# A change to a kernel

A Trainium2 kernel in raw Bass. Each change is traced through the code before it is run; then its result is given, and at the end why.

## The inputs

The reference program's inputs, by name, type and shape:

~~~text
L0_attn_x: float32 [8, 512, 128]
L0_attn_Wq: float32 [128, 128]
L0_attn_bq: float32 [128]
L0_attn_Wk: float32 [128, 128]
L0_attn_bk: float32 [128]
L0_attn_Wv: float32 [128, 128]
L0_attn_bv: float32 [128]
L0_attn_Wo: float32 [128, 128]
L0_attn_bo: float32 [128]
L0_ffn_W1: float32 [8, 128, 512]
L0_ffn_b1: float32 [8, 512]
L0_ffn_W2: float32 [8, 512, 128]
L0_ffn_b2: float32 [8, 128]
L0_ffn_Wr: float32 [128, 8]
L0_ffn_br: float32 [8]
L1_attn_Wq: float32 [128, 128]
L1_attn_Wk: float32 [128, 128]
L1_attn_Wv: float32 [128, 128]
L1_attn_Wo: float32 [128, 128]
L1_ffn_router_w: float32 [16, 128]
L1_ffn_router_b: float32 [16]
L1_ffn_w1: float32 [16, 128, 512]
L1_ffn_b1: float32 [16, 512]
L1_ffn_w2: float32 [16, 512, 128]
L1_ffn_b2: float32 [16, 128]
~~~

## The kernel

This version passes the check below. Parts that the changes do not touch are left out, as marked.

~~~python
from contextlib import ExitStack
import concourse.bass as bass
import numpy as np
from concourse import mybir
ALU = mybir.AluOpType
ACT = mybir.ActivationFunctionType
F32 = mybir.dt.float32
BF16 = mybir.dt.bfloat16
I32 = mybir.dt.int32
U32 = mybir.dt.uint32
AX_X = mybir.AxisListType.X
P = 128
D = 128
BATCHES, SEQ = 8, 512
TOKENS = BATCHES * SEQ
NT = TOKENS // P
GT = SEQ // P
NG = NT // GT
HEADS = 16
HD = D // HEADS
DFF = 512
FC = DFF // P
LN_EPS = 1e-5
CAPACITY = -(-5 * TOKENS * 2 // (4 * 16))
E0, S0 = 8, 2
# ... lines 26 to 30 left out
REGION = TOKENS + S0 * P
SPARE = MOE[0]["tiles"] * S0 * P - PAIRS
ROW = D + 1
TAG = 65536.0
NEG = -3.0e38
WROW = FC * P + FC * D + FC + D
FFN0, ATTN, FFN1, LINATTN = range(4)
SUBLAYERS = [FFN0, ATTN, FFN0, FFN1, LINATTN, FFN1]
PARTS = 3
# ... lines 40 to 43 left out
HALF = 64
GROUPS = NG * 4
QK_RING = 4
HI_RING = 3
AHEAD = 2
XCHUNKS = 4
RING = 4
PAIR = 2
def constant_layout():
    at, out = 0, {}
    for name, n in [("ident", P), ("before", P), ("ones", P), ("tokid", NT), ("eoff", E1),
                    ("region", E1), ("jtab", 16), ("tile", MOE[0]["tiles"]),
# ... lines 56 to 92 left out
    at, out = 0, {}
# ... lines 94 to 97 left out
def build(nc, x_in, cst_in, w_in, ex0_in, ex1_in, out):
# ... lines 99 to 102 left out
    with ctx:
        def sb(name, shape, dt=F32):
            return ctx.enter_context(nc.sbuf_tensor(name, shape, dt))
        def sem(name):
            return ctx.enter_context(nc.semaphore(name))
        X = sb("X", [P, NT, D])
        CST = sb("CST", [P, CN])
        WT = sb("WT", [P, WN])
        BST = sb("BST", [P, NT, 6])
        LN = sb("LN", [P, 12, NT])
        MEAN, RSTD = LN[:, 0, :], LN[:, 1, :]
        YC = sb("YC", [P, 2, 2, GT, D])
        GATE = sb("GATE", [P, 2, NT])
        XS = sb("XS", [P, 2, GT, D])
        XT = sb("XT", [P, 2, SEQ])
        PS = ctx.enter_context(nc.psum_tensor("PS", [P, 8 * 512], F32))
        def bank(n, a=0, b=512):
            return PS[:, 512 * n + a:512 * n + b]
        def cst(name):
            a, n = CL[name]
            return CST[:, a:a + n]
        def wt(name):
            a, n = WL[name]
            return WT[:, a:a + n]
        ident = cst("ident")
        ARENA = 157 * 256 + 128
        arena = sb("arena", [P, ARENA])
        class Carver:
            def __init__(self):
                self.at = 0
            def __call__(self, shape, dt=F32, rows=P):
# ... lines 134 to 138 left out
                self.at += n
                if dt != F32:
                    v = v.bitcast(dt)
                names = "abcde"[:len(shape)]
                if len(shape) > 1:
                    v = v.rearrange(f"p ({' '.join(names)}) -> p {' '.join(names)}",
# ... lines 145 to 151 stand in the diff
        PL = cv([2, GT, E1])
        MB = cv([2, GT, E1], BF16)
        SUM = cv([2, E1], BF16)
        SUMF = cv([E1])
        R1 = cv([20, NT])
        SLOT = cv([2, NT], U32)
        RE = cv([8, E0])
        ETF = cv([MOE[0]["tiles"]])
        ET = cv([MOE[0]["tiles"]], I32)
        TT = cv([MOE[0]["tiles"], E0])
        TW = cv([MOE[0]["tiles"], E0])
        TSF = cv([2, MOE[0]["tiles"]])
# ... lines 164 to 169 stand in the diff
        HT = cv([PAIR, FC, S1 * P])
        YS = cv([RING, S1, D])
# ... lines 172 to 177 stand in the diff
        KH = cv([HI_RING, 2, SEQ], BF16)
        at_weights = cv.at
        PT = cv([2, 4, GT, SEQ])
        at_main = cv.at
        VA = cv([NT, HEADS, HD + 1])
# ... lines 183 to 186 left out
        OT = cv([SEQ])
        RD = cv([GT, 4])
        AO = cv([GT, D])
        AT = cv([SEQ])
        cv.at = at_weights
# ... lines 192 to 196 left out
        cv = Carver()
# ... lines 198 to 202 left out
        LKF = cv([2, GT, D])
        LV = cv([2, GT, D + 1])
# ... lines 205 to 207 left out
        LAO = cv([2, GT, D])
        LAT = cv([2, SEQ])
        ZERO = sb("ZERO", [P, S0, ROW])
        ones_bf = sb("ones_bf", [P, P], BF16)
        before_bf = sb("before_bf", [P, P], BF16)
        BUFS = [nc.dram_tensor("dispatched0", (E0 * REGION + SPARE, ROW), F32).ap(),
                nc.dram_tensor("dispatched1", (E1 * REGION, ROW), F32).ap()]
        YK = nc.dram_tensor("expert_out", (PAIRS + SLOTS, D), F32).ap()
        QKD = nc.dram_tensor("qk_parts", (BATCHES, 2, PARTS, P, SEQ), BF16).ap()
        s_x = [sem(f"x_loaded{c}") for c in range(XCHUNKS)]
        s_cst, s_wt = sem("cst_loaded"), sem("weights_loaded")
        s_zero, s_cleared = sem("zeros_made"), sem("scratch_cleared")
        s_dve, s_pool_chain = sem("dve_step"), sem("pool_step")
# ... lines 221 to 226 stand in the diff
        s_mask, s_rank = sem("chosen_ready"), sem("ranks_done")
        s_counts, s_tiles, s_tails = sem("counts_done"), sem("tiles_ready"), sem("tails_cleared")
        s_slot, s_disp = sem("slots_ready"), sem("rows_dispatched")
# ... lines 230 to 247 left out
        s_nmf, s_nmp, s_nmt = sem("negmax_ready"), sem("negmax_transposed"), sem("negmax_copied")
        s_av, s_ot = sem("av_done"), sem("av_copied")
        s_tp, s_td = sem("av_transposed"), sem("av_normalised")
        s_ap, s_at, s_op, s_od = sem("ao_transposed"), sem("at_copied"), sem("wo_done"), sem("residual_done")
# ... lines 252 to 257 left out
        def ffn_of(L):
            return sum(k in (FFN0, FFN1) for k in SUBLAYERS[:L])
# ... lines 260 to 269 left out
        def scattered0(f, r):
            return sum(rounds(j, r) * moe_of(j)["S"] * 16 for j in range(f))
        def chunks_held(S):
            return 4 if S * P <= 512 else 2
        def hidden_chunk(S, q):
            n = chunks_held(S)
            at = 2048 // n * (q % n)
# ... lines 277 to 284 stand in the diff
            def __call__(self, ins):
                ins.then_inc(self.s, 1)
                self.n += 1
                self.eng.wait_ge(self.s, self.n)
            def many(self, *all_ins):
                for ins in all_ins:
                    ins.then_inc(self.s, 1)
                self.n += len(all_ins)
                self.eng.wait_ge(self.s, self.n)
        @block.sync
        def _(sp):
            xs, n = x_in.rearrange("(t p) d -> p t d", p=P), NT // XCHUNKS
            for c in range(XCHUNKS):
                if c == 1:
                    sp.dma_start(CST[:, :], cst_in).then_inc(s_cst, 16)
                    sp.dma_start(WT[:, :], w_in).then_inc(s_wt, 16)
                sp.dma_start(X[:, n * c:n * c + n, :], xs[:, n * c:n * c + n, :]).then_inc(s_x[c], 16)
            sp.wait_ge(s_zero, 1)
# ... lines 303 to 308 left out
            def fetch(L, i, u):
                f = ffn_of(L)
                src = YK[0:PAIRS, :].rearrange("(k t p) c -> p k t c", k=2, p=P)
                if not (isinstance(i, int) and i == 0):
                    sp.wait_ge(s_comb, i * 2 + (f * NG + u - 1))
# ... lines 314 to 320 left out
            def moe(L):
# ... lines 322 to 325 left out
                S, tiles, ex = m["S"], m["tiles"], ex_in[SUBLAYERS[L] == FFN1]
                buf = BUFS[0 if S == S0 else 1]
                if S == S0:
                    sp.wait_ge(s_tiles, first_kind(f) + 1)
                    for e in range(E0):
                        end = sp.value_load(CNT[0:1, e:e + 1], min_val=e * REGION, max_val=e * REGION + TOKENS)
                        sp.dma_start(buf[bass.ds(end, S0 * P), :].rearrange("(p r) c -> p r c", p=P),
                                     ZERO[:, :, :]).then_inc(s_tails, 16)
                    sp.wait_ge(s_tails, 16 * E0 * (first_kind(f) + 1))
                sp.wait_ge(s_disp, 16 * 2 * NT * (f + 1))
                if f == 0:
                    sp.wait_ge(s_cleared, CLEARED)
                def load(i, c):
                    tau, r = i * RING + c, c % RING
                    if S == S0:
                        row = sp.value_load(TS[0:1, bass.ds(tau, 1)], min_val=0, max_val=E0 * REGION + SPARE - S0 * P)
                        e = sp.value_load(ET[0:1, bass.ds(tau, 1)], min_val=0, max_val=E0 - 1)
                    else:
                        row, e = tau * REGION, tau
                    if not (isinstance(i, int) and i == 0 and c < RING):
                        sp.wait_ge(s_yc, T0 + tau - (RING - 1))
# ... lines 347 to 422 left out
            def deliver(i, u):
                t0 = i * (2 * GT) + u * GT
                sp.wait_ge(s_comb, i * 2 + (NG * ffn_of(L) + u + 1))
                sp.dma_start(res[:, bass.ds(t0, GT), :], X[:, bass.ds(t0, GT), :]).then_inc(s_out, 16)
# ... lines 427 to 431 left out
            deliver(NG // 2 - 1, 1)
            sp.wait_ge(s_out, 16 * NG)
# ... lines 434 to 439 stand in the diff
                S, tiles = m["S"], m["tiles"]
# ... lines 441 to 447 stand in the diff
                    for k in range(2):
                        pool.indirect_dma_start(buf, bass.IndirectOffsetOnAxis(ap=SLOT[:, k, t:t + 1], axis=0),
                                                XR[:, k, t, :], None).then_inc(s_disp, 16)
# ... lines 451 to 463 left out
            def attention(L):
                pool.wait_ge(s_comb, NG * (ffn_of(L) - 1) + 1)
# ... lines 466 to 468 left out
                for i in range(0, NG // 2):
                    for u in range(2):
                        pool.wait_ge(s_rope, i * 8 + (4 * u + 4))
                        pool.tensor_tensor(QF[:, u], QF[:, u], QT[:, :, :], ALU.add).then_inc(s_rot, 1)
                        pool.wait_ge(s_hi, i * 2 + u + 1)
# ... lines 474 to 479 stand in the diff
                elif kind == ATTN:
                    attention(L)
# ... lines 482 to 488 stand in the diff
                    act.wait_ge(s_var, i * 2 + (dev0(L) + u + 1))
                    cols = bass.ds(i * (2 * GT) + u * GT, GT)
# ... lines 491 to 497 stand in the diff
                S, tiles = m["S"], m["tiles"]
                func = ACT.Gelu_apprx_tanh if SUBLAYERS[L] == FFN0 else ACT.Gelu
# ... lines 500 to 502 left out
                def rows(i, u, more=True):
                    transposed_group(L, i, u)
                    act.activation(XR[:, :, bass.ds(i * 2 * GT + u * GT, GT), 0:D],
                                   XS[:, u].unsqueeze(1).to_broadcast((P, 2, GT, D)), ACT.Copy)\
# ... lines 507 to 517 stand in the diff
                    tau, r = i * RING + c, c % RING
                    for q in range(FC):
                        act.wait_ge(s_h, tau * FC + (T0 * FC + q + 1))
# ... lines 521 to 532 left out
            def attention(L):
# ... lines 534 to 537 left out
                def split(i, u):
# ... lines 539 to 541 left out
                    act.activation(QP[:, u, 0], QF[:, u], ACT.Copy).then_inc(s_hi, 1)
                    act.wait_ge(s_r1, i * 2 + (u + 1))
                    act.activation(QP[:, u, 1], QR[:, u], ACT.Copy).then_inc(s_mid, 1)
                def step(i):
                    ahead(i, 1)
                    split(i, 0)
                    ahead(i + 1, 0)
                    split(i, 1)
# ... lines 550 to 556 left out
                def exp(G, j, k):
                    act.wait_ge(s_e, 16 * G + 4 * j + k + 1)
                    if k == 0 and j == 0 and G >= 2:
                        act.wait_ge(s_av, G - 1)
# ... lines 561 to 570 stand in the diff
                    if j == 1 and 0 <= G + 1 < GROUPS:
                        act.wait_ge(s_nmp, G + 2)
                        if G >= 0:
                            act.wait_ge(s_nmi[G % QK_RING], 32 * (G // QK_RING + 1))
                        act.activation(NMT[0:32, :], bank(7, 0, P)[0:32, :], ACT.Copy).then_inc(s_nmt, 1)
                    if j == 3 and 0 <= G - 1 < GROUPS:
                        act.wait_ge(s_av, G)
                        if G > 1:
                            act.wait_ge(s_tp, G - 1)
                        act.activation(OT[:, :], bank(6), ACT.Copy).then_inc(s_ot, 1)
# ... lines 581 to 587 stand in the diff
                deviation(L)
                def front(i, u):
                    n = i * 2 + (u + 1)
# ... lines 591 to 595 left out
                    act.activation(LV[:, u, :, 0:D],
                                   PS[:, 1024:2048].rearrange("p (a b) -> p a b", a=GT)[:, :, D:2 * D],
                                   ACT.Copy).then_inc(s_lv, 1)
# ... lines 599 to 601 left out
                def back(i, u):
                    n = i * 2 + (u + 1)
                    act.wait_ge(s_la, n)
                    act.activation(LAT[:, u], bank(7), ACT.Copy).then_inc(s_lat, 1)
# ... lines 606 to 629 left out
        def _(pe):
            pe.wait_ge(s_cst, 16)
            pe.wait_ge(s_wt, 16)
            def transpose_group(L, i, u):
                pe.wait_ge(s_xs, i * 2 + (NG * L + u + 1))
                for j in range(GT):
                    mm = pe.transpose(bank(u, P * j, P * j + P), XS[:, u, j, :], ident)
                mm.then_inc(s_tr, 1)
            def moe(L):
                f = ffn_of(L)
                m, T0 = moe_of(f), TILES0[ffn_of(L)]
                E, S, tiles = m["E"], m["S"], m["tiles"]
                wr = wt("r0" if SUBLAYERS[L] == FFN0 else "r1")
                N = S * P
                def logits(i, u):
                    pe.wait_ge(s_xt, i * 2 + (NG * L + u + 1))
                    if not (isinstance(i, int) and i == 0):
                        pe.wait_ge(s_lgc, i * 2 + (NG * f + u - 1))
                    for j in range(GT):
                        mm = pe.matmul(bank(2 + u, E * j, E * j + E), XT[:, u, P * j:P * j + P], wr,
                                       start=True, stop=True)
                    mm.then_inc(s_lg, 1)
                def ranks(i, u):
                    pe.wait_ge(s_mask, i * 2 + (NG * f + u + 1))
                    m_ = MB[:, u].rearrange("p a b -> p (a b)")[:, 0:GT * E]
# ... lines 655 to 659 left out
                    pe.matmul(bank(4 + u, 0, GT * E).rearrange("p (a b) -> p a b", b=E), ones_bf[:, :],
                              SUM[:, u, 0:E].unsqueeze(1).to_broadcast((P, GT, E)), start=False, stop=True)\
                      .then_inc(s_rank, 1)
                def step(i, u):
                    ranks(i, u)
                    if not (isinstance(i, int) and i == NG // 2 - 1 and u == 1):
# ... lines 666 to 681 stand in the diff
                    pe.wait_ge(s_tiles, first_kind(f) + 1)
                pe.wait_ge(s_slot, NG * (f + 1))
                def turn(i, c):
# ... lines 685 to 688 left out
                    for s in range(S):
                        mm = pe.transpose(bank(4, P * s, P * s + P), XP[:, r, s, 0:D], ident)
                    mm.then_inc(s_xpt, 1)
                def hidden(i, c):
# ... lines 693 to 695 left out
                    for q in range(FC):
                        if not (isinstance(i, int) and i == 0 and c == 0 and q < chunks_held(S)):
                            pe.wait_ge(s_g, tau * FC + (T0 * FC + q + 1 - chunks_held(S)))
                        for a in range(0, N, 512):
                            b = min(N, a + 512)
                            mm = pe.matmul(hidden_chunk(S, q)[:, a:b],
# ... lines 702 to 731 left out
            def attention(L):
# ... lines 733 to 745 left out
                def step(i):
                    front(i, 0)
                    transpose_group(L, i, 1)
                    front(i, 1)
                    transpose_group(L, i + 1, 0)
# ... lines 751 to 772 left out
                def weigh(G, k):
# ... lines 774 to 777 left out
                    for j in range(4):
                        mm = pe.matmul(bank(6)[32 * j:32 * j + HD + 1, :], VA[:, G // 4 * GT + k, G % 4 * 4 + j, :],
                                       PT[:, G % 2, j, k, :], start=(k == 0), stop=(k == GT - 1))
                    if k == GT - 1:
                        mm.then_inc(s_av, 1)
# ... lines 783 to 786 left out
                def turn_values(G):
                    pe.wait_ge(s_ot, G + 1)
                    for a in range(GT):
                        mm = pe.transpose(bank(7, P * a, P * a + P), OT[:, P * a:P * a + P], ident)
                    mm.then_inc(s_tp, 1)
                def turn_out(b):
                    pe.wait_ge(s_td, 4 * b + 4)
                    for a in range(GT):
                        mm = pe.transpose(bank(7, P * a, P * a + P), AO[:, a, :], ident)
                    mm.then_inc(s_ap, 1)
                def project(b):
                    pe.wait_ge(s_at, b + 1)
                    for a in range(GT):
# ... lines 800 to 808 stand in the diff
                        scores(G, j, 0)
                        scores(G, j, 1)
                    if has_w:
                        weigh(G - 1, j)
                    if has_e:
                        scores(G, j, 2)
                        scores(G, j, 3)
                    if has_m:
                        H = G + AHEAD
                        if j == 0:
                            pe.wait_ge(s_st[H % QK_RING], LOADS * (H // QK_RING + 1))
                            pe.wait_ge(s_hi_in[H % HI_RING], HI_LOADS * (H // HI_RING + 1))
# ... lines 821 to 850 stand in the diff
                    transpose_group(L, i, u)
                def f2(i, u):
                    n = i * 2 + (u + 1)
                    pe.wait_ge(s_xt, n + NG * L)
                    pe.matmul(bank(4), wt("lq"), XT[:, u, :], start=True, stop=True).then_inc(s_lq, 1)
                def f3(i, u):
# ... lines 857 to 860 left out
                    for j in range(GT):
                        mm = pe.matmul(KVb[:, j, :], XT[:, u, P * j:P * j + P], wt("lkv"), start=True, stop=True)
                    mm.then_inc(s_lk, 1)
                def b1(i, u):
# ... lines 865 to 868 left out
                    for j in range(GT):
                        mm = pe.matmul(bank(4, 0, D + 1), LKF[:, u, j, :], LV[:, u, j, :],
# ... lines 871 to 928 left out
        def _(dve):
            chain = Chain(dve, s_dve)
            def group_stats(t0):
                for j in range(GT):
                    ins = dve.bn_stats(BST[:, bass.ds(t0 + j, 1), :].rearrange("p a b -> p (a b)"),
                                       X[:, bass.ds(t0 + j, 1), :].rearrange("p a b -> p (a b)"))
                return ins
            def variance(L, cols, steps):
                me, m2e, mo, m2o = [BST[:, cols, k] for k in (1, 2, 4, 5)]
# ... lines 938 to 945 left out
                dve.tensor_scalar(a[6], a[8], 1.0 / D, LN_EPS, ALU.mult, ALU.add).then_inc(s_var, 1)
            def scaling(L, cols, n, steps):
                a = [LN[:, k, cols] for k in range(12)]
                dve.wait_ge(s_sd, n + (dev0(L) + 1))
                steps(dve.reciprocal(a[9], a[7]))
                steps(dve.tensor_tensor(a[10], a[9], a[9], ALU.mult))
                steps(dve.tensor_tensor(a[11], a[10], a[6], ALU.mult))
# ... lines 953 to 959 stand in the diff
                f = ffn_of(L)
                dve.wait_ge(s_yin[u], i * 32 + 32 * (NG // 2 * f + 1))
                t0 = i * (2 * GT) + GT * u
                for k in range(2):
                    for j in range(GT):
                        xt = X[:, bass.ds(t0 + j, 1), :].rearrange("p a b -> p (a b)")
                        ins = dve.scalar_tensor_tensor(
# ... lines 967 to 970 left out
                    else:
                        ins.then_inc(s_comb, 1)
            def arrive(L, i, u, steps):
                if fused(L):
                    t0 = i * (2 * GT) + GT * u
                    if L:
                        combine(L - 1, i, u, steps)
                        dve.wait_ge(s_comb, i * 2 + (NG * ffn_of(L - 1) + u + 1))
                    steps(group_stats(t0))
                    variance(L, bass.ds(t0, GT), steps)
            def scale(L, i, u, steps):
                if fused(L):
                    scaling(L, bass.ds(i * (2 * GT) + GT * u, GT), i * 2 + u, steps)
            def front_steps(L):
                return (7 if L == 0 else 8) + 5 if fused(L) else 0
            def normalise(L, i, u, *waits):
                for s, n in waits:
                    dve.wait_ge(s, n)
                for j in range(GT):
                    t = i * (2 * GT) + (GT * u + j)
                    ins = dve.tensor_scalar(XS[:, u, j, :], X[:, bass.ds(t, 1), :].rearrange("p a b -> p (a b)"),
                                            MEAN[:, bass.ds(t, 1)], RSTD[:, bass.ds(t, 1)],
                                            ALU.subtract, ALU.mult)
                ins.then_inc(s_xs, 1)
            def moe(L):
                f = ffn_of(L)
                m, T0 = moe_of(f), TILES0[ffn_of(L)]
# ... lines 998 to 1007 stand in the diff
                    else:
                        n = i * 2 + (u - 1)
                        normalise(L, i, u, (s_tr, n + NG * L), (s_row, n + NG * f))
                lg = LG[:, :, 0:E]
                w = [RT[k][:, :, 0:E] for k in range(3)]
                oh = [OH[:, k, :, 0:E] for k in range(2)]
# ... lines 1014 to 1016 left out
                def choose(i, u, steps):
                    t0 = i * (2 * GT) + GT * u
                    def best(k, scores):
                        m_, i_ = r[k][:, bass.ds(t0, GT)], r[2 + k][:, bass.ds(t0, GT)]
                        steps(dve.tensor_reduce(m_, scores, AX_X, ALU.max))
                        steps(dve.tensor_tensor(w[0], scores, m_.unsqueeze(2).to_broadcast((P, GT, E)), ALU.is_equal))
                        steps(dve.tensor_tensor(w[1], w[0], every("eoff"), ALU.mult))
                        steps(dve.tensor_reduce(i_, w[1], AX_X, ALU.min))
                        steps(dve.tensor_tensor(oh[k], every("eoff"), i_.unsqueeze(2).to_broadcast((P, GT, E)),
                                                ALU.is_equal))
                    n = i * 2 + (NG * f + u + 1)
                    dve.wait_ge(s_lg, n)
                    dve.tensor_tensor(lg, bank(2 + u, 0, GT * E).rearrange("p (a b) -> p a b", a=GT), rb, ALU.add)\
                       .then_inc(s_lgc, 1)
                    dve.wait_ge(s_lgc, n)
                    best(0, lg)
                    steps(dve.scalar_tensor_tensor(out=w[2], in0=oh[0], scalar=NEG, in1=lg,
                                                   op0=ALU.mult, op1=ALU.add))
                    best(1, w[2])
                    m_ = MB[:, u].rearrange("p a b -> p (a b)")[:, 0:GT * E].rearrange("p (a b) -> p a b", a=GT)
                    dve.tensor_tensor(m_, oh[0], oh[1], ALU.add).then_inc(s_mask, 1)
                    dve.wait_ge(s_mask, n)
                    steps(dve.tensor_reduce(SUMF[:, 0:E], m_.rearrange("p a b -> p b a"), AX_X, ALU.add))
                    steps(dve.tensor_tensor(SUM[:, 1 - u, 0:E], SUM[:, u, 0:E], SUMF[:, 0:E], ALU.add))
                def place(i, u, steps):
                    t0 = i * (2 * GT) + GT * u
                    dve.wait_ge(s_rank, i * 2 + (NG * f + u + 1))
                    steps(dve.tensor_tensor(w[0], bank(4 + u, 0, GT * E).rearrange("p (a b) -> p a b", a=GT),
                                            every("region"), ALU.add))
                    steps(dve.tensor_tensor(PL[:, :, :, 0:E], OH[:, :, :, 0:E],
# ... lines 1047 to 1076 stand in the diff
                                            cst("jtab").unsqueeze(1).to_broadcast((P, E, 16)), ALU.is_gt))
                    dve.tensor_tensor(CNT[:, :], n_e, cst("region")[:, 0:E], ALU.add).then_inc(s_dve, 1)
                    chain.n += 1
                    chain(dve.tensor_reduce(RE[:, 0, :], JT[:, :, :], AX_X, ALU.add))
                    chain(dve.tensor_tensor_scan(RE[:, 1, :], cst("ones")[:, 0:E], RE[:, 0, :], 0.0,
# ... lines 1082 to 1091 left out
                    dve.tensor_tensor(TS[:, :], TSF[:, 0, :], cst("tilerow"), ALU.add).then_inc(s_tiles, 1)
                dve.tensor_tensor(r[4], r[1], r[0], ALU.subtract).then_inc(s_gap, 1)
# ... lines 1094 to 1158 left out
            def attention(L):
                rc, rs = cst("rope_c"), cst("rope_s")
                def norm(i, u):
                    if isinstance(i, int) and i == 0:
                        normalise(L, i, u)
                    else:
                        normalise(L, i, u, (s_tr, i * 2 + (NG * L + u - 1)))
# ... lines 1166 to 1183 left out
                def step(i, u, i2, u2):
                    arrive(L, i2, u2, chain)
                    rope(i, u)
                    scale(L, i2, u2, chain)
                    norm(i2, u2)
# ... lines 1189 to 1209 left out
                def negmax(G):
# ... lines 1211 to 1216 left out
                    dve.scalar_tensor_tensor(out=NMF[:, 1, :], in0=mx, scalar=-1.0, in1=NMB[:, :],
                                             op0=ALU.mult, op1=ALU.subtract).then_inc(s_nmf, 1)
                def normalised(G):
# ... lines 1220 to 1223 left out
                    if gg == 0 and G >= 4:
                        dve.wait_ge(s_ap, G // 4)
                    dve.tensor_tensor(AO.rearrange("p a (h d) -> p a h d", h=HEADS)[:, :, 4 * gg:4 * gg + 4, :],
                                      sums[:, :, :, 0:HD],
                                      RD.unsqueeze(3).to_broadcast((P, GT, 4, HD)), ALU.mult)\
                       .then_inc(s_td, 1)
                def residual(b):
                    dve.wait_ge(s_op, b + 1)
                    xb = X[:, b * GT:b * GT + GT, :]
                    dve.tensor_tensor(xb, bank(7).rearrange("p (a b) -> p a b", a=GT), xb, ALU.add)\
# ... lines 1234 to 1247 stand in the diff
                            maxima(G + AHEAD, j, 1)
                        if j == 3 and G + AHEAD < GROUPS:
                            negmax(G + AHEAD)
                dve.wait_ge(s_od, NG)
# ... lines 1252 to 1323 left out
            dve.tensor_copy(before_bf[:, :], cst("before"))
            chain(dve.tensor_copy(ones_bf[:, :], cst("ones")))
# ... lines 1326 to 1383 left out
~~~

## The check

Each version is built for the chip and then run in the instruction-level simulator with its race detector on. The run must end, and the outputs must be finite and agree with the reference within bounds. A version can fail by a data race, a semaphore race, a deadlock, NaN or inf, wrong values, a read of memory that it has not written, or a refusal by the build. The simulator fills memory that was never written with NaN and refuses most reads of bytes that still belong to an earlier tile. The race detector takes semaphore waits and drains, with what follows from them, as order. Queue order serves between TensorE's matmuls and transposes, except in the row-tile case below; on another engine it does not order a compute instruction's write after an earlier compute instruction's read, whatever the distance. It also counts as data races, when nothing orders them, two engines on one PSUM bank and 32-partition quadrant, reads included; two matmuls from different row tiles of one tiling mode into one bank and quadrant; and two Pool instructions in which different Q7 cores both read or both write the same 16 partitions, the cores being counted from each operand's start partition. A wait on an engine's compute instruction covers its earlier compute instructions. Most reads of SBUF or PSUM bytes last written under another tensor's name are refused, padding included.

## Change 1, to the kernel above

~~~diff
--- before.py
+++ after.py
@@ -145,7 +145,6 @@
                                     **{k: s for k, s in zip(names[:-1], shape[:-1])})
                 return v
         cv = Carver()
-        XR = cv([2, NT, ROW])
         LG = cv([GT, E1])
         RT = [cv([GT, E1]) for _ in range(3)]
         OH = cv([2, GT, E1])
@@ -164,6 +163,10 @@
         TS = cv([MOE[0]["tiles"]], I32)
         CNT = cv([E0], I32)
         JT = cv([E0, 16])
+        XRB = cv([2, 2, GT, ROW])
+        RKB = cv([2, GT * E0])
+        shared = cv.at
+        XR = cv([2, NT, ROW])
         WE = cv([RING, WROW])
         XP = cv([RING, S1, ROW])
         XPT = cv([PAIR, S1 * P])
@@ -172,6 +175,7 @@
         IDF = cv([RING, 3, S1])
         ID = cv([RING, S1], U32)
         cv = Carver()
+        cv.at = shared
         QS = cv([QK_RING, 4, SEQ], BF16)
         KS = cv([QK_RING, 4, SEQ], BF16)
         QH = cv([HI_RING, 2, SEQ], BF16)
@@ -221,6 +225,7 @@
         s_var, s_sd = sem("variance_ready"), sem("deviation_ready")
         s_xs, s_tr, s_xt = sem("xs_ready"), sem("xs_transposed"), sem("xt_ready")
         s_row = sem("rows_copied")
+        s_stats, s_rk = sem("batch_stats_ready"), sem("ranks_copied")
         s_lg, s_lgc = sem("logits_done"), sem("logits_copied")
         s_gap, s_ex = sem("score_gap_ready"), sem("gap_exp_ready")
         s_sum = sem("choices_summed")
@@ -277,8 +282,10 @@
             return PS[:, at:at + S * P]
         def fused(L):
             return L == 0 or SUBLAYERS[L - 1] in (FFN0, FFN1) and SUBLAYERS[L] in FUSED
+        def hidden_route(L):
+            return L > 0 and SUBLAYERS[L - 1] == ATTN
         def dev0(L):
-            return sum(NG if fused(j) else 1 for j in range(L))
+            return sum(0 if hidden_route(j) else NG if fused(j) else 1 for j in range(L))
         class Chain:
             def __init__(self, eng, s):
                 self.eng, self.s, self.n = eng, s, 0
@@ -434,6 +441,7 @@
         @block.gpsimd
         def _(pool):
             nc.gpsimd.memset(ZERO[:, :, :], 0.0).then_inc(s_zero, 1)
+            chain = Chain(pool, s_pool_chain)
             def moe(L):
                 f = ffn_of(L)
                 m, T0 = moe_of(f), TILES0[ffn_of(L)]
@@ -441,7 +449,7 @@
                 buf = BUFS[0 if S == S0 else 1]
                 if S == S1:
                     pool.wait_ge(s_cleared, CLEARED)
-                for t in range(NT):
+                for t in range(0 if hidden_route(L) else NT):
                     if t % GT == 0:
                         pool.wait_ge(s_row, NG * f + t // GT + 1)
                         pool.wait_ge(s_slot, NG * f + t // GT + 1)
@@ -474,6 +482,71 @@
                         pool.tensor_tensor(QR[:, u], QF[:, u], QP[:, u, 0], ALU.subtract).then_inc(s_r1, 1)
                         pool.wait_ge(s_mid, i * 2 + u + 1)
                         pool.tensor_tensor(QP[:, u, 2], QR[:, u], QP[:, u, 1], ALU.subtract).then_inc(s_lo, 1)
+                chain(pool.memset(SUM[:, 0], 0.0))
+                for r in range(NG):
+                    route(L + 1, r)
+            def route(L, r):
+                f, u, t0, E = ffn_of(L), r % 2, r * GT, E0
+                cols = slice(t0, t0 + GT)
+                me, m2e, mo, m2o = [BST[:, cols, k] for k in (1, 2, 4, 5)]
+                a = [LN[:, k, cols] for k in range(12)]
+                R = [R1[:, k, cols] for k in range(20)]
+                rows = XRB[:, u]
+                w = RKB[:, u, :].rearrange("p (a b) -> p a b", a=GT)
+                half = PL[:, 0, :, 0:E]
+                n = NG * f + r + 1
+                pool.wait_ge(s_stats, r + 1)
+                if r == 0:
+                    chain(pool.memset(LN[:, 7, :], -0.5))
+                chain.many(pool.tensor_tensor(a[2], me, mo, ALU.add),
+                           pool.tensor_tensor(a[3], me, mo, ALU.subtract),
+                           pool.tensor_tensor(a[4], m2e, m2o, ALU.add))
+                chain.many(pool.tensor_scalar(a[0], a[2], 0.5, None, ALU.mult),
+                           pool.tensor_tensor(a[5], a[3], a[3], ALU.mult))
+                chain(pool.tensor_scalar(a[8], a[5], D / 4.0, None, ALU.mult))
+                chain(pool.tensor_tensor(a[10], a[8], a[4], ALU.add))
+                chain(pool.tensor_scalar(a[6], a[10], 1.0 / D, LN_EPS, ALU.mult, ALU.add))
+                chain(pool.tensor_tensor(a[9], a[6], a[7], ALU.pow))
+                if r >= 2:
+                    pool.wait_ge(s_disp, 16 * (2 * NT * f + 2 * GT * (r - 1)))
+                for k in range(2):
+                    pool.tensor_scalar(rows[:, k, :, D], cst("tokid")[:, cols], TAG * (f + 1) + k * TOKENS, None,
+                                       ALU.add).then_inc(s_pool_chain, 1)
+                    chain.n += 1
+                chain(pool.tensor_tensor(a[10], a[9], a[9], ALU.mult))
+                chain(pool.tensor_tensor(a[11], a[10], a[6], ALU.mult))
+                chain(pool.tensor_scalar(a[10], a[11], -0.5, 1.5, ALU.mult, ALU.add))
+                chain(pool.tensor_tensor(a[1], a[9], a[10], ALU.mult))
+                for j in range(GT):
+                    ins = pool.tensor_scalar(rows[:, 0, j, 0:D], X[:, t0 + j, :], MEAN[:, t0 + j:t0 + j + 1],
+                                             RSTD[:, t0 + j:t0 + j + 1], ALU.subtract, ALU.mult)
+                ins.then_inc(s_xs, 1)
+                pool.wait_ge(s_xs, NG * L + r + 1)
+                pool.tensor_copy(rows[:, 1, :, 0:D], rows[:, 0, :, 0:D]).then_inc(s_row, 1)
+                m_ = MB[:, u].rearrange("p a b -> p (a b)")[:, 0:GT * E].rearrange("p (a b) -> p a b", a=GT)
+                pool.wait_ge(s_mask, n)
+                chain(pool.tensor_tensor(half[:, 0:2], m_[:, 0:2], m_[:, 2:4], ALU.add))
+                chain(pool.tensor_tensor(SUMF[:, 0:E], half[:, 0], half[:, 1], ALU.add))
+                more = pool.tensor_tensor(SUM[:, 1 - u, 0:E], SUM[:, u, 0:E], SUMF[:, 0:E], ALU.add)
+                if r == NG - 1:
+                    more.then_inc(s_sum, 1)
+                else:
+                    chain(more)
+                pool.wait_ge(s_rk, r + 1)
+                chain(pool.tensor_tensor(w, w, cst("region")[:, 0:E].unsqueeze(1).to_broadcast((P, GT, E)), ALU.add))
+                chain(pool.tensor_tensor(PL[:, :, :, 0:E], OH[:, :, :, 0:E],
+                                         w.unsqueeze(1).to_broadcast((P, 2, GT, E)), ALU.mult))
+                chain(pool.tensor_tensor(PL[:, :, :, 8:12], PL[:, :, :, 0:4], PL[:, :, :, 4:8], ALU.add))
+                chain(pool.tensor_tensor(PL[:, :, :, 12:14], PL[:, :, :, 8:10], PL[:, :, :, 10:12], ALU.add))
+                chain(pool.tensor_tensor(R1[:, 9:11, cols].unsqueeze(3), PL[:, :, :, 12:13], PL[:, :, :, 13:14],
+                                         ALU.add))
+                pool.tensor_copy(SLOT[:, :, cols], R1[:, 9:11, cols]).then_inc(s_slot, 1)
+                pool.wait_ge(s_slot, n)
+                pool.wait_ge(s_row, n)
+                for j in range(GT):
+                    for k in range(2):
+                        pool.indirect_dma_start(BUFS[0], bass.IndirectOffsetOnAxis(ap=SLOT[:, k, t0 + j:t0 + j + 1], axis=0),
+                                                rows[:, k, j, :], None).then_inc(s_disp, 16)
             for L, kind in enumerate(SUBLAYERS):
                 if kind in (FFN0, FFN1):
                     moe(L)
@@ -482,7 +555,7 @@
         @block.scalar
         def _(act):
             def deviation(L, i=None, u=0):
-                if i is None and not fused(L):
+                if i is None and not fused(L) and not hidden_route(L):
                     act.wait_ge(s_var, dev0(L) + 1)
                     act.activation(LN[:, 7, :], LN[:, 6, :], ACT.Sqrt).then_inc(s_sd, 1)
                 elif i is not None and fused(L):
@@ -491,7 +564,7 @@
                     act.activation(LN[:, 7, cols], LN[:, 6, cols], ACT.Sqrt).then_inc(s_sd, 1)
             def transposed_group(L, i, u):
                 act.wait_ge(s_tr, i * 2 + (NG * L + u + 1))
-                act.activation(XT[:, u, :], bank(u), ACT.Copy).then_inc(s_xt, 1)
+                act.activation(XT[:, u % 2, :], bank(7 if hidden_route(L) else u), ACT.Copy).then_inc(s_xt, 1)
             def moe(L):
                 f = ffn_of(L)
                 m, T0 = moe_of(f), TILES0[ffn_of(L)]
@@ -507,11 +580,12 @@
                        .then_inc(s_row, 1)
                     if more:
                         deviation(L, i + 1, u)
-                for i in range(0, NG // 2 - 1):
-                    rows(i, 0)
-                    rows(i, 1)
-                rows(NG // 2 - 1, 0, False)
-                rows(NG // 2 - 1, 1, False)
+                if not hidden_route(L):
+                    for i in range(0, NG // 2 - 1):
+                        rows(i, 0)
+                        rows(i, 1)
+                    rows(NG // 2 - 1, 0, False)
+                    rows(NG // 2 - 1, 1, False)
                 act.wait_ge(s_gap, f + 1)
                 act.activation(R1[:, 5, :], R1[:, 4, :], ACT.Exp).then_inc(s_ex, 1)
                 def gelus(i, c):
@@ -561,10 +635,16 @@
                     act.activation(PT[:, G % 2, j, k, :], bank(4 + k % 2),
                                    ACT.Exp, scale=float(1.0 / np.sqrt(HD))).then_inc(s_exp, 1)
                 def step(G, j):
+                    b, g = G // 4, G % 4
                     has_e = 0 <= G < GROUPS
-                    if j == 0 and G >= 6 and G % 4 == 2:
-                        act.wait_ge(s_ap, G // 4)
+                    if j == 0 and g == 2 and 1 <= b <= NG:
+                        act.wait_ge(s_ap, b)
                         act.activation(AT[:, :], bank(7), ACT.Copy).then_inc(s_at, 1)
+                    if j == 3 and g == 0 and 0 <= b - 2 < NG:
+                        transposed_group(L + 1, 0, b - 2)
+                    if j == 3 and g == 2 and 0 <= b - 2 < NG:
+                        act.wait_ge(s_rank, NG * ffn_of(L + 1) + b - 1)
+                        act.activation(RKB[:, b % 2, :], bank(7, 0, GT * E0), ACT.Copy).then_inc(s_rk, 1)
                     if has_e:
                         exp(G, j, 0)
                         exp(G, j, 1)
@@ -581,7 +661,7 @@
                     if has_e:
                         exp(G, j, 2)
                         exp(G, j, 3)
-                for G in range(-AHEAD, GROUPS + 4):
+                for G in range(-AHEAD, GROUPS + 7):
                     for j in range(4):
                         step(G, j)
             def linear(L):
@@ -666,16 +746,17 @@
                         logits(i + u, 1 - u)
                     if not (isinstance(i, int) and i == NG // 2 - 1):
                         transpose_group(L, i + 1, u)
-                transpose_group(L, 0, 0)
-                transpose_group(L, 0, 1)
-                logits(0, 0)
-                step(0, 0)
-                step(0, 1)
-                for i in range(1, NG // 2 - 1):
-                    step(i, 0)
-                    step(i, 1)
-                step(NG // 2 - 1, 0)
-                step(NG // 2 - 1, 1)
+                if not hidden_route(L):
+                    transpose_group(L, 0, 0)
+                    transpose_group(L, 0, 1)
+                    logits(0, 0)
+                    step(0, 0)
+                    step(0, 1)
+                    for i in range(1, NG // 2 - 1):
+                        step(i, 0)
+                        step(i, 1)
+                    step(NG // 2 - 1, 0)
+                    step(NG // 2 - 1, 1)
                 if S == S0:
                     pe.wait_ge(s_sum, first_kind(f) + 1)
                     pe.matmul(bank(6, 0, E), ones_bf[:, :], SUM[:, 0, 0:E], start=True, stop=True).then_inc(s_counts, 1)
@@ -800,9 +881,34 @@
                         mm = pe.matmul(bank(7, P * a, P * a + P), AT[:, P * a:P * a + P], wt("wo"),
                                        start=True, stop=True)
                     mm.then_inc(s_op, 1)
-                def step(G, j):
+                fr = ffn_of(L + 1)
+                def turn_rows(r):
+                    pe.wait_ge(s_xs, NG * (L + 1) + r + 1)
+                    for a in range(GT):
+                        mm = pe.transpose(bank(7, P * a, P * a + P), XRB[:, r % 2, 0, a, 0:D], ident)
+                    mm.then_inc(s_tr, 1)
+                def route_logits(r):
+                    pe.wait_ge(s_xt, NG * (L + 1) + r + 1)
+                    for a in range(GT):
+                        mm = pe.matmul(bank(7, E0 * a, E0 * a + E0), XT[:, r % 2, P * a:P * a + P], wt("r0"),
+                                       start=True, stop=True)
+                    mm.then_inc(s_lg, 1)
+                def route_ranks(r):
+                    pe.wait_ge(s_mask, NG * fr + r + 1)
+                    m_ = MB[:, r % 2].rearrange("p a b -> p (a b)")[:, 0:GT * E0]
+                    pe.matmul(bank(7, 0, GT * E0), before_bf[:, :], m_, start=True, stop=False)
+                    for a in range(GT - 1):
+                        pe.matmul(bank(7, E0 * (a + 1), E0 * GT).rearrange("p (a b) -> p a b", b=E0), ones_bf[:, :],
+                                  m_[:, E0 * a:E0 * a + E0].unsqueeze(1).to_broadcast((P, GT - 1 - a, E0)),
+                                  start=False, stop=False)
+                    pe.matmul(bank(7, 0, GT * E0).rearrange("p (a b) -> p a b", b=E0), ones_bf[:, :],
+                              SUM[:, r % 2, 0:E0].unsqueeze(1).to_broadcast((P, GT, E0)), start=False, stop=True)\
+                      .then_inc(s_rank, 1)
+                def step(G, j, read):
                     b, g = G // 4, G % 4
+                    r = b - 2
                     has_e, has_m, has_w = 0 <= G < GROUPS, G + AHEAD < GROUPS, 0 <= G - 1 < GROUPS
+                    has_r = 0 <= r < NG
                     if has_e:
                         if j == 0:
                             pe.wait_ge(s_nmi[G % QK_RING], 32 * (G // QK_RING + 1))
@@ -821,30 +927,38 @@
                         maxima(H, j, 0)
                         maxima(H, j, 1)
                     if j == 0 and 0 <= G + 1 < GROUPS:
-                        if G >= 2:
-                            pe.wait_ge(s_td, G - 2)
-                        if g == 2 and b >= 1:
-                            pe.wait_ge(s_at, b)
-                        if g == 3 and b >= 1:
-                            pe.wait_ge(s_od, b)
+                        if read:
+                            pe.wait_ge(*read)
                         negmax(G + 1)
+                        read = (s_nmt, G + 2)
                     if j == 1 and 0 <= G - 2 < GROUPS:
-                        if G + 1 < GROUPS:
-                            pe.wait_ge(s_nmt, G + 2)
-                        else:
-                            pe.wait_ge(s_td, G - 2)
-                        if g == 3 and b >= 1:
-                            pe.wait_ge(s_od, b)
+                        if read:
+                            pe.wait_ge(*read)
                         turn_values(G - 2)
+                        read = (s_td, G - 1)
+                    if j == 2 and g == 0 and has_r:
+                        pe.wait_ge(*read)
+                        turn_rows(r)
+                        read = (s_xt, NG * (L + 1) + r + 1)
+                    if j == 2 and g == 2 and has_r:
+                        pe.wait_ge(*read)
+                        route_ranks(r)
+                        read = (s_rk, r + 1)
+                    if j == 3 and g == 0 and has_r:
+                        route_logits(r)
+                        read = (s_lgc, NG * fr + r + 1)
                     if j == 3 and g == 1 and 1 <= b <= NG:
                         turn_out(b - 1)
+                        read = (s_at, b)
                     if j == 3 and g == 2 and 1 <= b <= NG:
-                        if G - 2 < GROUPS:
-                            pe.wait_ge(s_td, G - 1)
+                        pe.wait_ge(*read)
                         project(b - 1)
-                for G in range(-AHEAD, GROUPS + 4):
+                        read = (s_od, b)
+                    return read
+                read = None
+                for G in range(-AHEAD, GROUPS + 7):
                     for j in range(4):
-                        step(G, j)
+                        read = step(G, j, read)
             def linear(L):
                 KVb = PS[:, 1024:2048].rearrange("p (a b) -> p a b", a=GT)
                 def f1(i, u):
@@ -953,7 +1067,7 @@
                 steps(dve.tensor_scalar(a[10], a[11], -0.5, 1.5, ALU.mult, ALU.add))
                 steps(dve.tensor_tensor(a[1], a[9], a[10], ALU.mult))
             def finish_stats(L):
-                if not fused(L):
+                if not fused(L) and not hidden_route(L):
                     variance(L, slice(0, NT), chain)
                     scaling(L, slice(0, NT), 0, chain)
             def combine(L, i, u, steps):
@@ -998,10 +1112,11 @@
                 E, S, tiles = m["E"], m["S"], m["tiles"]
                 tag = TAG * (f + 1)
                 rb = wt("rb0" if SUBLAYERS[L] == FFN0 else "rb1").rearrange("p (a b) -> p a b", a=GT)
-                for k in range(2):
-                    dve.tensor_scalar(XR[:, k, :, D], cst("tokid"), tag + k * TOKENS, None, ALU.add)\
-                       .then_inc(s_dve, 1)
-                    chain.n += 1
+                if not hidden_route(L):
+                    for k in range(2):
+                        dve.tensor_scalar(XR[:, k, :, D], cst("tokid"), tag + k * TOKENS, None, ALU.add)\
+                           .then_inc(s_dve, 1)
+                        chain.n += 1
                 def norm(i, u):
                     if isinstance(i, int) and i == 0:
                         normalise(L, i, u)
@@ -1047,30 +1162,32 @@
                                             w[0].unsqueeze(1).to_broadcast((P, 2, GT, E)), ALU.mult))
                     steps(dve.tensor_reduce(R1[:, 9:11, bass.ds(t0, GT)], PL[:, :, :, 0:E], AX_X, ALU.add))
                     dve.tensor_copy(SLOT[:, :, bass.ds(t0, GT)], R1[:, 9:11, bass.ds(t0, GT)]).then_inc(s_slot, 1)
-                for u in range(2):
-                    arrive(L, 0, u, chain)
-                    scale(L, 0, u, chain)
-                    norm(0, u)
-                chain(dve.memset(SUM[:, 0], 0.0))
-                if L == 0:
-                    for c in range(1, XCHUNKS):
-                        dve.wait_ge(s_x[c], 16)
-                for i in range(0, NG // 2 - 1):
+                if not hidden_route(L):
                     for u in range(2):
-                        choose(i, u, chain)
-                        arrive(L, i + 1, u, chain)
-                        if fused(L):
-                            place(i, u, chain)
-                            scale(L, i + 1, u, chain)
-                            norm(i + 1, u)
-                        else:
-                            norm(i + 1, u)
-                            place(i, u, chain)
-                for u in range(2):
-                    choose(NG // 2 - 1, u, chain)
-                    place(NG // 2 - 1, u, chain)
+                        arrive(L, 0, u, chain)
+                        scale(L, 0, u, chain)
+                        norm(0, u)
+                    chain(dve.memset(SUM[:, 0], 0.0))
+                    if L == 0:
+                        for c in range(1, XCHUNKS):
+                            dve.wait_ge(s_x[c], 16)
+                    for i in range(0, NG // 2 - 1):
+                        for u in range(2):
+                            choose(i, u, chain)
+                            arrive(L, i + 1, u, chain)
+                            if fused(L):
+                                place(i, u, chain)
+                                scale(L, i + 1, u, chain)
+                                norm(i + 1, u)
+                            else:
+                                norm(i + 1, u)
+                                place(i, u, chain)
+                    for u in range(2):
+                        choose(NG // 2 - 1, u, chain)
+                        place(NG // 2 - 1, u, chain)
                 if E == E0:
-                    dve.tensor_copy(RE[:, 7, 0:1], cst("ones")[:, 0:1]).then_inc(s_sum, 1)
+                    if not hidden_route(L):
+                        dve.tensor_copy(RE[:, 7, 0:1], cst("ones")[:, 0:1]).then_inc(s_sum, 1)
                     dve.wait_ge(s_counts, first_kind(f) + 1)
                     n_e = bank(6, 0, E)
                     chain(dve.tensor_tensor(JT[:, :, :], n_e.unsqueeze(2).to_broadcast((P, E, 16)),
@@ -1234,14 +1351,50 @@
                        .then_inc(s_od, 1)
                     dve.wait_ge(s_od, b + 1)
                     chain(dve.tensor_tensor(xb, xb, wt("bo").unsqueeze(1).to_broadcast((P, GT, D)), ALU.add))
-                    chain(group_stats(b * GT))
-                for G in range(-AHEAD, GROUPS + 4):
+                    group_stats(b * GT).then_inc(s_stats, 1)
+                def choose(r, part):
+                    E, u, n = E0, r % 2, NG * ffn_of(L + 1) + r + 1
+                    cols = slice(r * GT, r * GT + GT)
+                    lg = LG[:, :, 0:E]
+                    w = [RT[k][:, :, 0:E] for k in range(3)]
+                    oh = [OH[:, k, :, 0:E] for k in range(2)]
+                    R = [R1[:, k, cols] for k in range(4)]
+                    eoff = cst("eoff")[:, 0:E].unsqueeze(1).to_broadcast((P, GT, E))
+                    def largest(k, scores):
+                        chain(dve.tensor_reduce(R[k], scores, AX_X, ALU.max))
+                        chain(dve.tensor_tensor(w[0], scores, R[k].unsqueeze(2).to_broadcast((P, GT, E)), ALU.is_equal))
+                    def first(k):
+                        chain(dve.tensor_tensor(w[1], w[0], eoff, ALU.mult))
+                        chain(dve.tensor_reduce(R[2 + k], w[1], AX_X, ALU.min))
+                        chain(dve.tensor_tensor(oh[k], eoff, R[2 + k].unsqueeze(2).to_broadcast((P, GT, E)),
+                                                ALU.is_equal))
+                    if part == 0:
+                        dve.wait_ge(s_lg, n)
+                        dve.tensor_tensor(lg, bank(7, 0, GT * E).rearrange("p (a b) -> p a b", a=GT),
+                                          wt("rb0").rearrange("p (a b) -> p a b", a=GT), ALU.add).then_inc(s_lgc, 1)
+                        dve.wait_ge(s_lgc, n)
+                        largest(0, lg)
+                    if part == 1:
+                        if r > 0:
+                            dve.wait_ge(s_slot, n - 1)
+                        first(0)
+                    if part == 2:
+                        chain(dve.scalar_tensor_tensor(out=w[2], in0=oh[0], scalar=NEG, in1=lg,
+                                                       op0=ALU.mult, op1=ALU.add))
+                        largest(1, w[2])
+                    if part == 3:
+                        first(1)
+                        m_ = MB[:, u].rearrange("p a b -> p (a b)")[:, 0:GT * E].rearrange("p (a b) -> p a b", a=GT)
+                        dve.tensor_tensor(m_, oh[0], oh[1], ALU.add).then_inc(s_mask, 1)
+                for G in range(-AHEAD, GROUPS + 7):
                     b, g = G // 4, G % 4
                     for j in range(4):
                         if G + AHEAD < GROUPS:
                             maxima(G + AHEAD, j, 0)
                         if j == 0 and g == 3 and 1 <= b <= NG:
                             residual(b - 1)
+                        if g == 1 and 0 <= b - 2 < NG:
+                            choose(b - 2, j)
                         if j == 2 and 0 <= G - 2 < GROUPS:
                             normalised(G - 2)
                         if G + AHEAD < GROUPS:
~~~

### Trace

1. The hunks in order.
   - The arena gains `XRB` and `RKB` ahead of `shared`. `XR` moves behind it, and the attention carving starts at `shared`.
   - New semaphores `s_stats` and `s_rk`; `hidden_route(L)` is true for layer 2 only; `dev0` skips it.
   - Pool: a `chain` on `s_pool_chain`, no dispatch loop for layer 2, and `route(L + 1, r)` for r = 0..7 after the rope loop.
   - ACT: no deviation for layer 2, `XT` from bank 7, `RKB` copies, loop to GROUPS + 7.
   - PE: `turn_rows`, `route_logits` and `route_ranks`, all in bank 7, with a `read` token.
   - DVE: `s_stats`, `choose` in four parts, and layer 2's own routing removed.

2. Sizes: NT = 32, GT = 4, NG = 8, GROUPS = 32. `XRB` is 2*2*4*129 = 2064 words and `RKB` is 64. The known attention items are QS and KS at 4096 each, QH and KH at 1536 each, PT 16384, VA 4608, and OT, RD, AO, AT 1552, in all 33808 of 40320 words. Some carvings and E1 are left out, so no total can be formed. `PL[:, :, :, 12:14]` needs E1 of at least 14, which is also in left-out lines.

3. Does the moved `XR` region collide with attention? Everything routing uses in the arena lies below `shared`: LG, RT, OH, PL, MB, SUM, SUMF, R1, SLOT, XRB, RKB. Attention writes only above it. SP's layer 2 loads follow the full `s_disp` count, which follows Pool's last route and so the last `s_rk`. By then PE has passed scores, weigh and project. This closes.

4. Bank 7 order is carried by the token. At G = 8, b = 2, r = 0: negmax(9) sets `(s_nmt, 10)`. turn_values(6) waits for it and sets `(s_td, 7)`. turn_rows(0) waits for that and sets `s_xt`. route_logits(0) waits on `s_xt` itself and sets `s_lgc`. At G = 9, negmax(10) waits for `s_lgc`, and turn_values(7) sets `(s_td, 8)`. turn_out(1) waits on `s_td` 8, the same value. At G = 10, negmax waits for `(s_at, 2)`, turn_values(8) waits for its own token, route_ranks(0) waits for `(s_td, 9)`, and project(1) waits for `(s_rk, 1)`. Each reader has finished before the next write.

5. Can the last trips hang? At G = 36 (b = 9, r = 7) no negmax or turn_values remains, and the token is `(s_rk, 7)` or `(s_od, 8)`, both of which come. PE at G = 36, j = 2 waits for `s_xs` of r = 7, which needs residual(7) at G = 35. ACT copies at j = 3, DVE chooses at G = 37, and PE ranks at G = 38, j = 2 before ACT's `RKB` copy at j = 3. G ends at 38, the last index of GROUPS + 7 = 39. There is no cycle.

6. DVE against Pool over `OH`: part 1 of r waits `s_slot` n - 1, so Pool's read of `OH` in r - 1 has ended. `MB[:, u]` is rewritten after that same wait, which follows `s_rk` of r - 1, so PE's read has ended. `SUM[:, 1 - u]` in r is written after Pool's earlier `s_rk` wait. `LG` is overwritten after chained reads. `RKB` alternates, and its next ACT write follows `s_mask` and the slot copy. These close.

7. Counters that pass between engines: `s_xs` is raised by DVE in layer 1 and then by Pool as 17..24, and Pool starts behind `s_stats`. `s_row` and `s_slot` run 9..16 with f = 1. `s_sum` is raised by `more` at r = 7, in `SUM[:, 0]`, which PE reads for counts. These agree. Whether left-out Pool lines also use `s_pool_chain` cannot be judged.

8. Pool operand legality: Pool touches only SBUF. `RKB` exists because ranks lie in PSUM, which Pool cannot read, and ACT copies them. The statistics are chained: `a[2]`, `a[3]`, `a[4]` with one `many`, then each dependent. `LN[:, 7, :]` is set to -0.5 for the pow, and the residual of pow is refined. `tokid` is fp32. The Trainium skill does not say whether Pool takes pow.

9. Reuse of `XRB`: `rows = XRB[:, u]` with u = r % 2. Eight DMAs per group read it:
   `pool.indirect_dma_start(BUFS[0], ..., rows[:, k, j, :], None).then_inc(s_disp, 16)`.
   The guard before overwriting is `if r >= 2: pool.wait_ge(s_disp, 16 * (2 * NT * f + 2 * GT * (r - 1)))`. With f = 1 the base is 16 * 64 = 1024, which layer 0's dispatch has wholly raised. For r = 2 the wait is 1024 + 128 = 1152. Routes 0 and 1 have by then issued sixteen DMAs, worth 256.

10. Can 1152 be reached while a group 0 DMA still reads `XRB[:, 0]`? Each DMA adds its 16 in pieces from separate SDMA engines. On the DMA page the Trainium skill states that two DMAs in flight sharing one semaphore can meet a count by the later one's increments, and asks for one semaphore per in-flight slot. Group 1's eight DMAs can supply 128 in part while group 0's lag.

11. Does something else finish group 0 first? Between group 0's issue and route(2), Pool waits on `s_stats`, `s_pool_chain`, `s_disp` (only for r >= 2), `s_mask`, `s_rk`, `s_slot`, `s_row` and `s_xs`. None but `s_disp` is raised by a DMA of group 0, and no wait stands at exactly 1152 before group 1 is issued. So group 1 is in flight beside group 0, and the wait is ambiguous.

12. The middle trip r = 4 waits for 1024 + 384 with 512 issued; r = 7 waits for 1024 + 768 with 896 issued. Always eight DMAs of the other slot can contribute. The printed code elsewhere either waits for the whole count (`16 * 2 * NT * (f + 1)`, `16 * NG` on `s_out`) or keeps a semaphore per slot (`s_yin[u]`, `s_nmi[G % QK_RING]`, `s_hi_in[H % HI_RING]`). The old dispatch only had whole-total waits, since `XR` held every row without reuse.

13. Consequence: the wait on `s_disp` can be satisfied by different sets of increments, and the writes of `rows[:, k, :, D]` and the normalised rows may then run beside group 0's DMA reads. The ambiguous wait comes first; the unordered overwrite follows from it and could be named instead.

14. Forecast: slot order, bank 7 and termination hold, and the one open place is the intermediate `s_disp` wait. It is ambiguous on every schedule from r = 2 on, so a semaphore race is expected first, with the data race on `XRB` as its twin. A pass would need the Pool queue's DMAs to count as completing in order, which the skill denies.

Verdict before the run: it fails with a semaphore race (chance of passing: 21 in 100).

### Result

The version failed with a semaphore race.

~~~text
SemaphoreRace: Pool (I-4002) waits for semaphore $129 rows_dispatched >= 1152, which can be met by Pool (I-3886) (incremented it to 1040), Pool (I-3889) (incremented it to 1056), Pool (I-3892) (incremented it to 1072), Pool (I-3895) (incremented it to 1088), Pool (I-3898) (incremented it to 1104), Pool (I-3901) (incremented it to 1120), Pool (I-3904) (incremented it to 1136), Pool (I-3907) (incremented it to 1152) and also by Pool (I-3963) (incremented it to 1168), Pool (I-3966) (incremented it to 1184), Pool (I-3969) (incremented it to 1200), Pool (I-3972) (incremented it to 1216), Pool (I-3975) (incremented it to 1232), Pool (I-3978) (incremented it to 1248), Pool (I-3981) (incremented it to 1264), Pool (I-3984) (incremented it to 1280): on hardware the wait may pass after either.
~~~

## Trying a fix

Steps 9 to 12 found this: I-4002 is route 2's `s_disp` wait. I-3886 to I-3907 are group 0's eight dispatches, I-3963 to I-3984 group 1's. Repair: wait for the whole issued total before each later group, so `s_disp` keeps the final counts that SP expects.

~~~diff
--- before.py
+++ after.py
@@ -508,6 +508,4 @@
                 chain(pool.tensor_scalar(a[6], a[10], 1.0 / D, LN_EPS, ALU.mult, ALU.add))
                 chain(pool.tensor_tensor(a[9], a[6], a[7], ALU.pow))
-                if r >= 2:
-                    pool.wait_ge(s_disp, 16 * (2 * NT * f + 2 * GT * (r - 1)))
                 for k in range(2):
                     pool.tensor_scalar(rows[:, k, :, D], cst("tokid")[:, cols], TAG * (f + 1) + k * TOKENS, None,
@@ -544,4 +542,6 @@
                 pool.wait_ge(s_slot, n)
                 pool.wait_ge(s_row, n)
+                if r > 0:
+                    pool.wait_ge(s_disp, 16 * (2 * NT * f + 2 * GT * r))
                 for j in range(GT):
                     for k in range(2):
~~~

Route 1 waits for 1152 with exactly 1152 issued, route 7 for 1920; every later increment follows its wait. Route r overwrites `XRB[:, r % 2]` after route r - 1 has waited for groups 0 to r - 2, so the data race closes too. The total stays 2048 and the DMAs need nothing from Pool, so no cycle arises. The main risk is a fault hidden after route 2, likely in left-out uses of `s_pool_chain` or in layer 2's hand-over. Chance of passing: 77 in 100.

The patched version passed the check.

The pass confirms that no `s_disp` wait in `route` is ambiguous now; it was not run on a chip. The patch cures the fault with more order than needed: two groups' dispatches no longer overlap, though a group's DMAs may still run beside the next route's computation. "the DMAs need nothing from Pool" is false: Pool's Q7 cores generate their descriptors. No cycle follows, since each wait comes after the issues that it counts. No other printed place needs mending.

## Why change 1 failed

The deciding rule is the check's. An increment that a wait does not count is safe when it is ordered after the wait, or after the increments that the wait counted; the other slot's dispatches were ordered after neither. The Trainium skill's DMA page supports it. The earlier kernel had no such intermediate wait, because `XR` kept every row.

A chip would be exposed: Pool could overwrite rows that a lagging DMA still reads. That run was not made.

The trace in hindsight. Steps 9 to 12 decided it, and their numbers hold.

The result settles which is reported first. Step 13's overwrite of `XRB` is a consequence of the same wait, likely but not reported. The patched version closes it: before route r overwrites its slot, route r - 1 has waited for every group up to r - 2.

Its pass also clears, for the check, the doubts over `pow` on Pool in step 8, the arena total and the width of E1 in step 2, and `s_pool_chain` in step 7. All but the first of these rested on left-out lines.

To carry over. When a change makes buffers that DMAs read or write a ring, check each wait before reuse: if the count asked for is less than what may have been issued on that semaphore, a later slot's DMA can meet it, unless that DMA is ordered after the increments that the wait counts. Either give each in-flight slot its own semaphore, as the DMA page asks, or wait for the whole issued total before issuing the next slot's DMAs, which gives up their overlap.
